# A change to a kernel

A Trainium2 kernel in raw Bass for eight cores. Each change is traced through the code before it is run; then its result is given, and at the end why.

## The inputs

The reference program's inputs, by name, type and shape, before any split over the cores:

~~~text
x: float32 [32, 64, 128]
ctx_1024: float32 [32, 1601, 128]
L0_xattn_Wq: float32 [128, 128]
L0_xattn_bq: float32 [128]
L0_xattn_Wk: float32 [128, 128]
L0_xattn_bk: float32 [128]
L0_xattn_Wv: float32 [128, 128]
L0_xattn_bv: float32 [128]
L0_xattn_Wo: float32 [128, 128]
L0_attn_w_qkv: float32 [128, 384]
L0_attn_b_qkv: float32 [384]
L0_attn_a_q: float32 [8, 16]
L0_attn_b_q: float32 [16, 8]
L0_attn_a_v: float32 [8, 16]
L0_attn_b_v: float32 [16, 8]
L0_attn_w_proj: float32 [128, 128]
L0_attn_b_proj: float32 [128]
L0_ffn_gate_w: float32 [8, 128]
L0_ffn_w1: float32 [8, 512, 128]
L0_ffn_w2: float32 [8, 128, 512]
L0_ffn_w3: float32 [8, 512, 128]
~~~

## The kernel

This version passes the check below. Parts that the changes do not touch are left out, as marked.

~~~python
from contextlib import ExitStack
import concourse.bass as bass
from concourse import mybir
import numpy as np
F32 = mybir.dt.float32
BF16 = mybir.dt.bfloat16
U32 = mybir.dt.uint32
I32 = mybir.dt.int32
ALU = mybir.AluOpType
ACT = mybir.ActivationFunctionType
AX = mybir.AxisListType
CORES = 8
B_ALL, N, C = 32, 64, 128
B = B_ALL // CORES
M = 1601
H, D = 16, 8
T = B * N
TILES = T // 128
PAIRS = H // 2
GROUPS = 2
GP = PAIRS // GROUPS
MT = -(-M // 128)
MPAD = MT * 128
LAST_ROWS = M - 128 * (MT - 1)
K_PART = [0, 1, 2, 0, 1, 0]
Q_PART = [0, 0, 0, 1, 1, 2]
SLOTS = len(K_PART)
ROWS = SLOTS * 2 * D
CUTS = [(0, 402), (402, 400), (802, 400), (1202, 399)]
NCUT = len(CUTS)
UC = GP * NCUT
# ... lines 32 to 42 stand in the diff
KMID_AT_FIRST = {(0, 8): 0, (0, 11): 1, (1, 1): 2, (1, 4): 3}
K1_MID_AT = {2: 0, 3: 1, 4: 2, 5: 3}
V_AT = {2: 0, 4: 1, 6: 2, 8: 3}
L_AT = {(0, 1, 10): 0, (1, 1, 10): 1, (1, 1, 12): 2, (2, 0, 2): 3}
SUMS_AT = {6: 0, 8: 1}
S2_BANKS = 3
QST_AT = 3
# ... lines 50 to 57 stand in the diff
EXPERTS, HID = 8, 512
HT = HID // 128
EPS = 1e-5
ROOT_BITS = float(0x5f3759df)
ROOT_STEPS = 3
ROOT_OPS = 2 + 3 * ROOT_STEPS - 1
SCALE = float(D) ** -0.5
LORA = 2.0
R = 16
BLOCKS = 4
N_FILLS = 6
WARM = 40
ONES_TWICE = 1.0019378662109375
HG = H // BLOCKS
SUM_ROWS = [16 + n % 16 for n in range(32)]
STAGES = ["turn", "q", "k", "v", "s0", "s1", "w0", "w1", "values", "project", "turn again", "gate"]
STAGE = {name: n for n, name in enumerate(STAGES)}
A_FROM = GROUPS * (B // TILES) + 1
STAGE_AT = {"turn": 10, "q": 12, "k": 13, "v": 16, "s0": 18, "s1": 20, "w0": 24, "w1": 25, "values": 27, "project": 29}
READ_LAG = 1
SHARED = STAGES[:5]
OWN_BANK = {"s1": 2, "w0": 0, "w1": 1, "values": 2, "project": 0, "turn again": 1, "gate": 0}
NORM_AT = {1: (0, 4), 2: (31, 32)}
EXP_AT = {"s0": 20, "s1": 22}
SUM_AT = {"s0": 21, "s1": 23}
EARLY_EXPERTS = 8
JOBS = [(e, (0,)) for e in range(EARLY_EXPERTS)] + [(e, (0, 1)) for e in range(EARLY_EXPERTS, EXPERTS)]
JOBS += [(e, (1,)) for e in range(EARLY_EXPERTS)]
UNITS = [(j, at) for j, (e, tiles) in enumerate(JOBS) for at in range(0, HT, HT // len(tiles))]
LAST_UNIT = [max(n for n, (jj, _) in enumerate(UNITS) if jj == j) for j in range(len(JOBS))]
FIRST = [("ident", 128), ("WqT0", 128), ("WkT0", 128), ("bq0", 1), ("bk0", 1), ("block_heads", 2 * GROUPS)]
BASE = [("WqT", C), ("WkT", C), ("bq", 1), ("bk", 1), ("head_rows", 2)]
CROSS = [("WvT", C), ("WoT", C), ("bv", 128), ("WoP", GROUPS * 2 * C)]
SELF = [("wqT", C), ("wvT", C), ("head_block", 128), ("Wp", C), ("WpP", GROUPS * C), ("sbv", 128),
        ("wk", HG * 128), ("sbk", HG), ("sbq", 2), ("gateT", EXPERTS), ("iota", EXPERTS), ("bp", C)]
LORAS = [("aqT", C), ("bbq", C), ("avT", C), ("bbv", C)]
def width(pack):
    return sum(w for _, w in pack)
def column(pack, name):
    at = 0
    for n, w in pack:
        if n == name:
            return slice(at, at + w)
        at += w
INS = {
    "x": (T, C), "ctxT": (B, C, M), "first": (128, width(FIRST)), "base": (128, width(BASE)),
    "cross": (128, width(CROSS)),
    "self": (128, width(SELF)), "lora": (R, width(LORAS)),
    "W1T": (C, EXPERTS, HID), "W3T": (C, EXPERTS, HID), "W2T": (128, EXPERTS, HT, C),
}
def neighbour(b, g, k):
    return divmod(GROUPS * b + g + k, GROUPS)
def k_at(b, g, m):
    return (K_AT if b else K_AT_FIRST).get((g, m)) if b + 2 < B else None
# ... lines 112 to 131 stand in the diff
    return max((i + 1 for i in range(n) if s1_bank(i) == bank), default=0)
def uses():
    out = [("m", 0, 0)]
    for b in range(B):
        for g in range(GROUPS):
            for s in range(MT):
                if (c := k_at(b, g, s)) is not None:
# ... lines 139 to 145 stand in the diff
                if (b, g, s) in L_AT:
                    out.append(("l", 0, L_AT[b, g, s]))
                out += [("a", 0, STAGE[n]) for n in SHARED if STAGE_AT[n] == MT * (GROUPS * b + g - A_FROM) + s]
    out.append(("y", B - 1, 0))
    return out
ORDER = uses()
IN_FRONT = [("k0", 0, 0), ("k0", 0, 1), ("k", 0, 0), ("k", 0, 1), ("k0", 0, 2), ("k", 0, 2), ("k0", 0, 3), ("k", 0, 3)]
IN_FRONT += [("k", 1, c) for c in range(NCUT)] + [("v", 0, 0), ("m", 0, 0)] + [("v", 0, c) for c in range(1, NV)]
IN_RING = [u for u in IN_FRONT if u[0] != "m"]
USE = {u: n for n, u in enumerate(IN_FRONT + [u for u in ORDER if u[0] != "a" and u not in IN_FRONT])}
def front_bank(kind, b, c):
    return 3 + IN_RING.index((kind, b, c)) % 3
def perceiver(nc, t, out):
    ctx = ExitStack()
    def sb(name, shape, dt=F32, where=ctx):
        return where.enter_context(nc.sbuf_tensor(name, shape, dt))
    def sem(name):
        return ctx.enter_context(nc.semaphore(name))
    def wait(eng, s, v):
        if v > 0:
            eng.wait_ge(s, v)
    def unit(b, g):
        return GROUPS * b + g
    def there(b, g=0):
        return 0 <= b < B
    def late(b, g, m):
        return MT * (unit(b, g) - A_FROM) + m
    def stage_at(tile, lag=0):
        for name, at in STAGE_AT.items():
            if at + lag == tile:
                return name
    def norm_tiles(n):
        return range(TILES) if n == 0 else [(n - 1) // 2]
    def norm_columns(n):
        tiles = norm_tiles(n)
# ... lines 181 to 183 left out
    with ctx:
# ... lines 185 to 232 left out
        V2 = sb("V2", [128, B, PAIRS, 32])
# ... lines 234 to 250 left out
        Qst = sb("Qst", [128, B, GROUPS, GP, 128], BF16, where=early)
        Kst = sb("Kst", [128, 2, PAIRS, MPAD], BF16, where=early)
        V = sb("V", [128, 2, MT, PAIRS, 32], where=early)
        P = sb("P", [128, P_SLOTS, 512], where=early)
# ... lines 255 to 289 left out
        ctx_in = [sem(f"ctx_in{n}") for n in range(B)]
# ... lines 291 to 365 left out
        def a_read(k, name):
            return {
                "turn": (ln_ev, 2 * k + 2), "q": (q2_done, k + 1), "k": (k2_done, 2 * k + 2), "v": (v2_done, 2 * k + 2),
                "s0": (c_sub, 2 * k + 1), "s1": (c_sub, 2 * k + 2), "w0": (c_trv, 2 * k + 1), "w1": (c_trv, 2 * k + 2),
                "values": (c_o, k + 1), "project": (x2_done, k + 1), "turn again": (ln_ev, 2 * k + 3),
# ... lines 371 to 381 left out
                eng.wait_ge(root, done + 3 * step + 4)
                eng.tensor_tensor(y, y, t, ALU.mult).then_inc(root if step < ROOT_STEPS - 1 else ln_stat, 1)
            eng.wait_ge(ln_stat, 4 * n + 3)
        block = ctx.enter_context(nc.Block())
        @block.sync
        def _(sp):
            sp.dma_start(x_all[:], t["x"].rearrange("(n p) c -> p n c", p=128)).then_inc(x_in, 16)
            for h, (at, w) in enumerate(HALF):
                sp.dma_start(ctx_of[0][:, at:at + w], t["ctxT"][0, :, at:at + w]).then_inc(ctx0_in[h], 16)
                if h == 0:
                    sp.dma_start(base[:], t["base"]).then_inc(base_in, 16)
            sp.dma_start(ctx_of[1], t["ctxT"][1]).then_inc(ctx_in[1], 16)
            sp.dma_start(cross[:], t["cross"]).then_inc(cross_in, 16)
            def group_rows(g):
                return slice(C // GROUPS * g, C // GROUPS * (g + 1))
            def q_slots():
                for s in range(SLOTS):
                    sp.dma_start(Qall[s:ROWS:SLOTS, :, :], qparts[:, Q_PART[s], :]).then_inc(qall_in, 16)
            def k_slots(b, g, parts=(0, 1, 2)):
                for s in range(SLOTS):
                    if K_PART[s] in parts:
                        sp.dma_start(Kst[s:ROWS:SLOTS, b % 2, GP * g:GP * g + GP, 0:M],
                                     Kpart[group_rows(g), b % 2, K_PART[s], :]).then_inc(kst_in[b % 2][g], 16)
            def k_stack(b):
                sp.wait_ge(klo_done, NCUT * (b + 1))
                for g in range(GROUPS):
                    sp.wait_ge(s2_done, MT * (unit(b - 2, g) + 1))
                    k_slots(b, g)
            sp.wait_ge(split, 4)
            q_slots()
            sp.wait_ge(khi1_done, NCUT)
            k_slots(0, 0, (0,))
            sp.wait_ge(kmid_done, NCUT)
            k_slots(0, 0, (1,))
# ... lines 416 to 424 stand in the diff
            k_slots(1, 0, (2,))
            k_slots(1, 1)
            for done in ones_made:
                sp.wait_ge(done, 1)
            sp.dma_start(Kst[96:99, 1, :, :], Kst[96:99, 0, :, :]).then_inc(ones_in, 16)
            sp.dma_start(selfw[:], t["self"]).then_inc(self_in, 16)
            sp.dma_start(lora[:], t["lora"]).then_inc(self_in, 16)
            sp.wait_ge(bank_full, 1 + USE["v", 0, NV - 1])
            sp.dma_start(ctx_of[3], t["ctxT"][3]).then_inc(ctx_in[3], 16)
            k_stack(2)
            sp.wait_ge(s2_done, MT + 1)
            sp.dma_start(W3T[:], t["W3T"]).then_inc(ffn_in, 16)
            k_stack(3)
            sp.wait_ge(bank_full, 1 + USE["v", 2, NV - 1])
            sp.dma_start(W1T[:], t["W1T"]).then_inc(ffn_in, 16)
            sp.wait_ge(bank_full, 1 + USE["v", B - 1, NV - 1])
            sp.wait_ge(qst_done, GROUPS * B)
            sp.dma_start(W2T[:], t["W2T"]).then_inc(ffn_in, 16)
            for k in range(TILES):
                sp.wait_ge(y_done, 1 + max(j for j, (e, tiles) in enumerate(JOBS) if k in tiles))
                sp.dma_start(out[128 * k:128 * k + 128], x_all[:, k, :]).then_inc(o_out, 16)
            sp.wait_ge(o_out, 16 * TILES)
        @block.gpsimd
        def _(pool):
            fills = [(Kst[0:96, n, :, M:MPAD], 0.0) for n in range(2)]
            fills += [(V[:, n, :, :, 16:32], 1.0) for n in range(2)]
            fills += [(lwq[:].rearrange("p a b c -> p (a b c)"), 0.0), (V2[:].rearrange("p a b c -> p (a b c)"), 0.0)]
            for n, (rows, value) in enumerate(fills):
                nc.gpsimd.memset(rows, value).then_inc(pads, 1)
                pool.wait_ge(pads, n + 1)
            nc.gpsimd.memset(ones_rows(0, 1), ONES_TWICE).then_inc(ones_made[1], 1)
            pool.wait_ge(ones_made[1], 1)
            def k_low(b, c):
                at, w = CUTS[c]
# ... lines 459 to 475 left out
            def divide(b, g):
                u = unit(b, g)
# ... lines 478 to 511 left out
            for b in range(B):
                for c in range(NCUT):
                    if b + 2 < B:
# ... lines 515 to 517 left out
                    if b + 2 < B:
                        k_low(b + 2, c)
                if b == B // TILES:
                    inverse_deviations(pool, 1)
                if b == B - 1:
# ... lines 523 to 525 left out
            divide(B - 1, 1)
# ... lines 527 to 531 left out
        def _(pe):
# ... lines 533 to 539 left out
            def bank(kind, b, c):
# ... lines 541 to 543 left out
                last, bb, cc = ORDER[before]
                if last == "a":
                    pe.wait_ge(*a_read(bb, STAGES[cc]))
# ... lines 547 to 553 left out
                pe.wait_ge(read, of_batch * bb + cc + 1)
            def bank_in_front(kind, b, c):
                before = IN_RING.index((kind, b, c)) - 3
                if before >= 0:
                    last, bb, cc = IN_RING[before]
                    pe.wait_ge({"k0": k0_done, "k": kf_done, "v": v_done}[last], NCUT * bb + cc + 1)
# ... lines 560 to 576 left out
            def v_chunk(b, c):
# ... lines 578 to 584 left out
                for m in range(VT * c, min(VT * c + VT, MT)):
                    w = 128 if m < MT - 1 else LAST_ROWS
# ... lines 587 to 589 left out
            def s1(b, g, n):
                u = unit(b, g)
                j, c = chunk_of(n)
                at, w = CUTS[c]
                number = S1_NUMBER[b, g, n]
                to = ps[:, s1_bank(number), 0:w]
                if b == 0:
                    if n == 0:
                        pe.wait_ge(q0_done, 1)
                    if j == 0:
                        pe.wait_ge(k0_done, c + 1)
                    if number == FIRST_BANKS.index(7):
                        pe.wait_ge(proj_ev, 1)
                    wait(pe, max_done, s1_before(number))
                    block = slice(32 * j, 32 * j + 32)
                    mm(to, Q0[block, g, :], K0[block, at:at + w], start=True, stop=True).then_inc(s1_done, 1)
                    return
                if n == 0:
                    pe.wait_ge(qst_done, u + 1)
                    pe.wait_ge(kst_in[b % 2][g], 16 * SLOTS * (b // 2 + 1))
                wait(pe, max_done, s1_before(number))
                mm(to, Qst[0:ROWS, b, g, j, :], Kst[0:ROWS, b % 2, GP * g + j, at:at + w],
                   start=True, stop=True).then_inc(s1_done, 1)
            def max_to_rows(b, g):
                if b or g:
                    bank("m", b, g)
                pe.wait_ge(nm_chain, 5 * unit(b, g) + 5)
# ... lines 617 to 619 left out
            def s2(b, g, m):
                u = unit(b, g)
# ... lines 622 to 630 left out
                n = MT * u + m
# ... lines 632 to 637 left out
            def av(b, g, m):
                u = unit(b, g)
                if m == 0:
                    pe.wait_ge(v_done, NV * (b + 1))
                    wait(pe, o_read, u)
                    if u == 0:
                        pe.wait_ge(max_done, s1_before(len(S1_NUMBER), 6))
                n = MT * u + m
                pe.wait_ge(exp_done, n + 1)
                w = 128 if m < MT - 1 else LAST_ROWS
                for j in range(GP):
                    last = mm(psO[32 * j:32 * j + 32, 0:128], V[0:w, b % 2, m, GP * g + j, :],
                              P[0:w, n % P_SLOTS, 128 * j:128 * j + 128], start=(m == 0), stop=(m == MT - 1))
                last.then_inc(av_done, 1)
            def project_out(b):
                bank("y", b, 0)
                pe.wait_ge(norm_done, unit(b, 1) + 1)
# ... lines 655 to 665 left out
            def first_s1(g, c):
                for n in range(GP * c, GP * c + GP):
                    s1(0, g, n)
# ... lines 669 to 678 left out
            first_k_chunk(2)
            k_chunk(0, 2)
            first_s1(0, 2)
            first_k_chunk(3)
            k_chunk(0, 3)
            first_s1(0, 3)
            for c in range(NCUT):
                k_chunk(1, c)
            v_chunk(0, 0)
            pe.wait_ge(made, 2)
            max_to_rows(0, 0)
            first_s1(1, 0)
            v_chunk(0, 1)
            v_chunk(0, 2)
            first_s1(1, 1)
            v_chunk(0, 3)
            pe.wait_ge(pads, N_FILLS)
            def into_projections(part):
                bank("l", 0, part)
                if part == 0:
                    mm(psM[:, 0:128], of_cross("bv"), of_cross("WoT"), start=True, stop=True)
                    pe.wait_ge(self_in, 16 * 2)
                    mm(psM[:, 128:256], of_lora("aqT"), of_lora("bbq"), start=True, stop=True)
                    last = mm(psM[:, 256:384], of_lora("avT"), of_lora("bbv"), start=True, stop=True)
                if part == 1:
                    pe.wait_ge(lora_ev, 4)
                    last = mm(psM, of_self("wqT"), lwq[:].rearrange("p a b c -> p (a b c)"), start=True, stop=True)
                if part == 2:
                    mm(psM[:, 0:128], of_self("wvT"), lwv[:], start=True, stop=True)
                    mm(psM[:, 128:256], lwv[:], of_self("sbv"), start=True, stop=True)
                    for a in range(HG):
                        last = mm(psM[:, 256 + 2 * a:258 + 2 * a], lwq[:, a].rearrange("p b c -> p (b c)"),
                                  of_self("sbq"), start=True, stop=True)
                if part == 3:
# ... lines 713 to 739 stand in the diff
                    if (b, g, m) in L_AT:
                        into_projections(L_AT[b, g, m])
                    if name := stage_at(late(b, g, m)):
                        stage(0, name)
            def stage(k, name):
                if k == 0 and name in SHARED:
                    bank("a", 0, STAGE[name])
                elif k == 0:
                    before = [n for n in STAGES[:STAGE[name]] if OWN_BANK.get(n) == OWN_BANK[name]]
                    pe.wait_ge(*(a_read(0, before[-1]) if before else (max_done, len(S1_NUMBER))))
                elif STAGE[name] < 2:
                    pe.wait_ge(max_done, len(S1_NUMBER))
                    pe.wait_ge(x1_done, B)
                else:
                    pe.wait_ge(*a_read(k, STAGES[STAGE[name] - 2]))
                to = a_bank(k, name)
                tokens = slice(128 * k, 128 * k + 128)
                if name == "turn":
                    turn_tiles(2 * k + 1, to)
                elif name in ("q", "k"):
                    pe.wait_ge(ln_ev, 2 * k + 2)
                    w, done = (Wq2[:], q2_pe) if name == "q" else (of_self("wk"), k2_pe)
                    for a in range(HG):
                        last = mm(to[:, 128 * a:128 * a + 128], w[:, 128 * a:128 * a + 128], xnT[:, tokens],
                                  start=True, stop=True)
                    last.then_inc(done, 1)
                elif name == "v":
                    pe.wait_ge(ln_ev, 2 * k + 2)
                    for e in range(2):
                        at = 128 * k + N * e
                        for h in range(2):
                            last = mm(to[N * h:N * h + N, 64 * e:64 * e + 64], xnT[:, at:at + N], Wv2[:, h, :],
                                      start=True, stop=True)
                    last.then_inc(v2_pe, 1)
                elif name in ("s0", "s1"):
                    pe.wait_ge(q2_done, k + 1)
                    pe.wait_ge(k2_done, 2 * k + 2)
                    for i in range(2):
                        r = 32 * (2 * (name == "s1") + i)
# ... lines 779 to 783 left out
                        if i == 0:
                            last.then_inc(c_half, 1)
                            pe.wait_ge(c_half, 2 * k + (name == "s1") + 1)
# ... lines 787 to 793 left out
                elif name == "values":
# ... lines 795 to 804 left out
                    pe.wait_ge(c_o, k + 1)
                    for g in range(GROUPS):
                        last = mm(to[:, 0:128], O2[:, g, :], WpP[:, g, :], start=(g == 0), stop=(g == GROUPS - 1))
                    last.then_inc(c_y, 1)
                elif name == "turn again":
                    turn_tiles(2 * k + 2, to)
                elif name == "gate":
                    pe.wait_ge(ln_ev, 2 * k + 3)
                    mm(to[:, 0:EXPERTS], xnT[:, tokens], of_self("gateT"), start=True, stop=True).then_inc(g_pe, 1)
            def hidden(n, parts=(0, 1)):
                j, at = UNITS[n]
                e, tiles = JOBS[j]
                pe.wait_ge(ln_ev, 2 * tiles[-1] + 3)
                tokens = slice(128 * tiles[0], 128 * tiles[-1] + 128)
                wait(pe, h_done, n - 1)
                w = 128 * len(tiles)
                for which in parts:
                    W = (W1T, W3T)[which]
                    for i in range(512 // w):
                        m = at + i
                        last = mm(ps[:, 1 + 2 * which + n % 2, w * i:w * i + w], W[:, e, 128 * m:128 * m + 128],
                                  xnT[:, tokens], start=True, stop=True)
                    last.then_inc(h_pe, 1)
            def expert_out(j):
                e, tiles = JOBS[j]
                pe.wait_ge(h_done, LAST_UNIT[j] + 1)
                wait(pe, y_done, j - 1)
                w = 128 * len(tiles)
                for k in range(len(tiles)):
                    for m in range(HT):
                        at = w * m + 128 * k
                        last = mm(ps[:, 5 + j % 2, 128 * k:128 * k + 128], hT[:, j % 2, at:at + 128], W2T[:, e, m, :],
                                  start=(m == 0), stop=(m == HT - 1))
                last.then_inc(y_pe, 1)
            for b in range(B):
# ... lines 840 to 847 stand in the diff
            pe.wait_ge(exp_done, MT * GROUPS * B)
            hidden(0)
            hidden(1, (0,))
            project_out(B - 1)
            hidden(1, (1,))
            pe.wait_ge(o_read, GROUPS * B)
            expert_out(0)
            hidden(2)
            expert_out(1)
            hidden(3, (0,))
            stage(1, "turn")
            for name in ("q", "k", "v"):
                stage(1, name)
            hidden(3, (1,))
            stage(1, "s0")
            expert_out(2)
            stage(1, "s1")
            hidden(4)
            expert_out(3)
            hidden(5, (0,))
            stage(1, "w0")
            stage(1, "w1")
            hidden(5, (1,))
            stage(1, "values")
            expert_out(4)
            stage(1, "project")
            hidden(6)
            expert_out(5)
            hidden(7)
            stage(1, "turn again")
            expert_out(6)
            stage(1, "gate")
            expert_out(7)
            for n in range(EARLY_EXPERTS, len(UNITS)):
                hidden(n)
# ... lines 883 to 887 left out
        def _(act):
# ... lines 889 to 918 left out
            def v_in(b, c):
                n = min(VT, MT - VT * c)
                w = 128 if c < NV - 1 else LAST_ROWS
                act.wait_ge(bank_full, USE["v", b, c] + 1)
                if b >= 2 and c == 0:
                    act.wait_ge(av_done, MT * unit(b - 1, 0))
# ... lines 925 to 927 left out
            def exp(b, g, m):
                u = unit(b, g)
                act.wait_ge(s2_done, MT * u + m + 1)
                n = MT * u + m
                wait(act, av_done, n + 1 - P_SLOTS)
                nc.scalar.activation(P[:, n % P_SLOTS, :], psS2[:, n % S2_BANKS, :], ACT.Exp).then_inc(exp_done, 1)
            def rows(b, g):
                act.wait_ge(bank_full, USE["m", b, g] + 1)
                act.wait_ge(qst_done, unit(b, g) + 1)
                nc.scalar.activation(Qst[96:99, b, g, :, :], psM[96:99, :].rearrange("p (j q) -> p j q", j=GP),
                                     ACT.Copy).then_inc(max_rows, 1)
            def read_out(b, g):
                u = unit(b, g)
                act.wait_ge(av_done, MT * u + MT)
# ... lines 942 to 970 left out
            for c in range(NCUT):
                k_high(1, c)
            def keys(k, tiles):
                act.wait_ge(k2_pe, k + 1)
                for a in tiles:
                    last = nc.scalar.activation(K2[:, a, :], a_bank(k, "k")[:, 128 * a:128 * a + 128], ACT.Identity,
                                                bias=of_self("sbk")[:, a:a + 1])
                last.then_inc(k2_done, 1)
            def read(k, name):
                bank = a_bank(k, name)
                if name == "turn":
                    evacuate(2 * k + 1, bank)
                elif name == "k":
                    keys(k, range(HG // 2))
                elif name == "v":
                    act.wait_ge(v2_pe, k + 1)
                    for h in range(2):
                        nc.scalar.activation(V2[N * h:N * h + N, 2 * k:2 * k + 2, :, D * h:D * h + D],
                                             bank[N * h:N * h + N, 0:128].rearrange("p (b a d) -> p b a d", b=2, d=D),
                                             ACT.Copy).then_inc(v2_done, 1)
                elif name in ("w0", "w1") and k:
                    half = int(name == "w1")
                    act.wait_ge(c_tr, 2 * k + half + 1)
                    nc.scalar.activation(P2T[:, half, :], bank, ACT.Copy).then_inc(c_trv, 1)
                elif name == "values" and k:
                    act.wait_ge(c_av, k + 1)
                    nc.scalar.activation(O2[:].rearrange("p g q -> p (g q)"), bank[:, 0:GROUPS * 128], ACT.Copy)\
                      .then_inc(c_o, 1)
                elif name == "turn again" and k:
                    evacuate(2 * k + 2, bank)
            def weights(n):
                act.wait_ge(c_sub, n + 1)
                nc.scalar.activation(P2[:, n % 2, :], P2[:, n % 2, :], ACT.Exp).then_inc(c_exp, 1)
            for b in range(B):
# ... lines 1005 to 1013 stand in the diff
                            k_middle(1, K1_MID_AT[m])
                        if (c := k_at(b, g, m)) is not None:
                            k_in(b + 2, c)
                        if g == 1 and m in V_AT and b + 1 < B:
                            v_in(b + 1, V_AT[m])
                        if L_AT.get((b, g, m)) == 1:
                            act.wait_ge(bank_full, USE["l", 0, 1] + 1)
                            nc.scalar.activation(Wq2[:], psM, ACT.Copy).then_inc(wq2_done, 1)
                        tile = late(b, g, m)
                        if name := stage_at(tile, READ_LAG):
                            read(0, name)
                        if stage_at(tile, READ_LAG + 1) == "k":
                            keys(0, range(HG // 2, HG))
                        for n, at in enumerate(EXP_AT.values()):
                            if at == tile:
                                weights(n)
            def gate(n):
                act.wait_ge(h_pe, 2 * n + 1)
                wait(act, h_done, n - 1)
                nc.scalar.activation(sil[:, n % 2, :], ps[:, 1 + n % 2, :], ACT.Tanh, scale=0.5).then_inc(h_sil, 1)
            def best(k):
                act.wait_ge(g_chain, 10 * k + 4)
                nc.scalar.activation(tw[:, 1, k:k + 1], tw[:, 0, k:k + 1], ACT.Exp).then_inc(g_exp, 1)
            read_out(B - 1, 1)
            gate(0)
            best(0)
            gate(1)
            gate(2)
            read(1, "turn")
            gate(3)
            read(1, "k")
            keys(1, range(HG // 2, HG))
            read(1, "v")
            weights(2)
# ... lines 1048 to 1052 left out
            read(1, "values")
# ... lines 1054 to 1061 left out
        def _(dve):
# ... lines 1063 to 1120 left out
            def chunk_max(b, g, n):
                j, c = chunk_of(n)
                number = S1_NUMBER[b, g, n]
                dve.wait_ge(s1_done, number + 1)
                v.tensor_reduce(mxc[:, g, j, c:c + 1], ps[:, s1_bank(number), 0:CUTS[c][1]], AX.X, ALU.max)\
                 .then_inc(max_done, 1)
            def split_max(b, g):
                u = unit(b, g)
                dve.wait_ge(max_done, S1_NUMBER[b, g, UC - 1] + 1)
                v.tensor_reduce(nmf[:, g, :], mxc[:, g, :, :], AX.X, ALU.max, negate=True).then_inc(nm_chain, 1)
                dve.wait_ge(nm_chain, 5 * u + 1)
                v.tensor_copy(nmp[:, g, :, 0], nmf[:, g, :]).then_inc(nm_chain, 1)
                dve.wait_ge(nm_chain, 5 * u + 2)
                v.tensor_tensor(nmf[:, g, :], nmf[:, g, :], nmp[:, g, :, 0], ALU.subtract).then_inc(nm_chain, 1)
                dve.wait_ge(nm_chain, 5 * u + 3)
                v.tensor_copy(nmp[:, g, :, 1], nmf[:, g, :]).then_inc(nm_chain, 1)
                dve.wait_ge(nm_chain, 5 * u + 4)
                v.tensor_tensor(nmp[:, g, :, 2], nmf[:, g, :], nmp[:, g, :, 1], ALU.subtract).then_inc(nm_chain, 1)
            def sums_up(b, g, half):
                u = unit(b, g)
                dve.wait_ge(o_read, u + 1)
                if half == 0:
                    v.stream_shuffle(den[:, g, :], O[:, g, :], SUM_ROWS).then_inc(den_done, 1)
                dve.wait_ge(den_done, 3 * u + 1)
                columns = den[:, g, N * half:N * half + N]
                v.reciprocal(columns, columns).then_inc(den_done, 1)
            def residual(b):
                dve.wait_ge(bank_full, USE["y", b, 0] + 1)
                dve.wait_ge(bo_done, 2)
                r = N * (b % 2)
                x = x_all[r:r + N, b // 2, :]
                v.tensor_tensor(x, psM[r:r + N, 0:C], x, ALU.add).then_inc(x1_done, 1)
            first_queries()
            queries()
            for n in range(UC):
                chunk_max(0, 0, n)
# ... lines 1157 to 1163 stand in the diff
                dve.wait_ge(bank_full, USE["l", 0, part] + 1)
                if part == 0:
                    v.tensor_copy(bo[:], psM[:, 0:128]).then_inc(bo_done, 1)
                    v.tensor_tensor(lw[:], psM[:, 128:384].rearrange("p (a c) -> p a c", a=2),
                                    of_self("head_block").unsqueeze(1).broadcast_to((128, 2, 128)), ALU.mult)\
                     .then_inc(lora_ev, 1)
                    dve.wait_ge(bo_done, 1)
                    v.tensor_tensor(x_all[:], x_all[:], bo[:].unsqueeze(1).broadcast_to((128, TILES, C)), ALU.add)\
                     .then_inc(bo_done, 1)
                    dve.wait_ge(lora_ev, 1)
                    v.scalar_tensor_tensor(lwv[:], lw[:, 1, :], LORA, ident, ALU.mult, ALU.add).then_inc(lora_ev, 1)
                    v.scalar_tensor_tensor(lw[:, 0, :], lw[:, 0, :], LORA, ident, ALU.mult, ALU.add).then_inc(lora_ev, 1)
                    dve.wait_ge(lora_ev, 3)
                    v.tensor_copy(lwq[:, :, :, 0:D], lw[:, 0, :].rearrange("p (i a d) -> p a i d", i=BLOCKS, d=D))\
                     .then_inc(lora_ev, 1)
                if part == 2:
                    v.tensor_copy(Wv2[:].rearrange("p h (a d) -> p h a d", d=D),
                                  psM[:, 0:128].rearrange("p (a h d) -> p h a d", h=2, d=D)).then_inc(lora_ev, 1)
                    v.tensor_copy(bv2[:], psM[:, 128:256]).then_inc(lora_ev, 1)
                    v.tensor_scalar(SBQ2[:], psM[:, 256:256 + 2 * HG].rearrange("p (a k) -> p a k", k=2)[:, :, 0], SCALE,
                                    None, ALU.mult).then_inc(lora_ev, 1)
                if part == 3:
                    v.tensor_tensor(bo2[:], psM[:, 0:C], of_self("bp"), ALU.add).then_inc(lora_ev, 1)
            def add_bias(k):
                dve.wait_ge(ln_stat, 4 * (2 * k + 1) + 4)
                v.tensor_tensor(x_all[:, k, :], x_all[:, k, :], bo2[:], ALU.add).then_inc(bo_done, 1)
            def read(k, name):
                bank = a_bank(k, name)
                if name == "q":
                    dve.wait_ge(q2_pe, k + 1)
                    v.scalar_tensor_tensor(Q2[:], bank.rearrange("p (a t) -> p a t", a=HG), SCALE,
                                           SBQ2[:].unsqueeze(2).broadcast_to((128, HG, 128)), ALU.mult, ALU.add)\
                     .then_inc(q2_done, 1)
                elif name in ("s0", "s1"):
                    half = int(name == "s1")
                    n = 2 * k + half
                    dve.wait_ge(c_s, n + 1)
                    scores = bank.rearrange("p (a k) -> p a k", k=N)
                    v.tensor_reduce(nm2[:, half, :], scores, AX.X, ALU.max, negate=True).then_inc(c_max, 1)
                    dve.wait_ge(c_max, n + 1)
                    wait(dve, c_tr, 2 * k)
                    v.tensor_tensor(P2[:, half, :].rearrange("p (a k) -> p a k", k=N), scores,
                                    nm2[:, half, :].unsqueeze(2).broadcast_to((128, 8, N)), ALU.add).then_inc(c_sub, 1)
                elif name in ("w0", "w1") and k == 0:
                    half = int(name == "w1")
                    dve.wait_ge(c_tr, half + 1)
                    v.tensor_copy(P2T[:, half, :], bank).then_inc(c_trv, 1)
                elif name == "turn again" and k == 0:
                    dve.wait_ge(ln_tr, 3)
                    v.tensor_copy(xnT[:, 0:128], bank[:, 0:128]).then_inc(ln_ev, 1)
                elif name == "values" and k == 0:
                    dve.wait_ge(c_av, 1)
                    v.tensor_copy(O2[:].rearrange("p g q -> p (g q)"), bank[:, 0:GROUPS * 128]).then_inc(c_o, 1)
                elif name == "project":
                    dve.wait_ge(c_y, k + 1)
                    dve.wait_ge(bo_done, 3 + k)
                    v.tensor_tensor(x_all[:, k, :], bank[:, 0:C], x_all[:, k, :], ALU.add).then_inc(x2_done, 1)
            def sums(n):
                dve.wait_ge(c_exp, n + 1)
                wait(dve, c_norm, n - 1)
                v.tensor_reduce(den2[:, n % 2, :], P2[:, n % 2, :].rearrange("p (a k) -> p a k", k=N), AX.X, ALU.add)\
                 .then_inc(c_sum, 1)
                dve.wait_ge(c_sum, 2 * n + 1)
                v.reciprocal(den2[:, n % 2, :], den2[:, n % 2, :]).then_inc(c_sum, 1)
            def step(b, g):
                prev = neighbour(b, g, -1)
                todo = s1_chunks(b, g)
                for m in range(MT):
                    tile = late(b, g, m)
# ... lines 1233 to 1242 stand in the diff
                        query_stack(b + 1, g)
                    if (c := k_middle_at(b, g, m)) is not None:
                        k_middle(b + 2, c)
                    if g == 0 and m == Y_AT + 1 and b:
                        residual(b - 1)
                    if L_AT.get((b, g, m), 1) != 1:
                        into_projections(L_AT[b, g, m])
                    for n, at in NORM_AT.items():
                        if at[0] == tile:
                            statistics(n)
                        if at[1] == tile:
                            if n == 2:
                                inverse_deviations(dve, n)
                            norm_rows(n)
                            if n % 2:
                                add_bias((n - 1) // 2)
                    for n, at in enumerate(SUM_AT.values()):
                        if at == tile:
                            sums(n)
            def best_two(k):
                done = 10 * k
                dve.wait_ge(g_pe, k + 1)
                v.tensor_copy(gs[:, k, :], a_bank(k, "gate")[:, 0:EXPERTS]).then_inc(g_chain, 1)
                dve.wait_ge(g_chain, done + 1)
                v.max(top[:, k, :], gs[:, k, :]).then_inc(g_chain, 1)
                dve.wait_ge(g_chain, done + 2)
                v.max_index(topi[:, k, :], top[:, k, :], gs[:, k, :]).then_inc(g_chain, 1)
                dve.wait_ge(g_chain, done + 3)
                v.tensor_copy(topf[:, k, :], topi[:, k, :])
                v.tensor_tensor(tw[:, 0, k:k + 1], top[:, k, 1:2], top[:, k, 0:1], ALU.subtract).then_inc(g_chain, 1)
            def combine(k):
                done = 10 * k
                dve.wait_ge(g_exp, k + 1)
                v.tensor_scalar(tw[:, 2, k:k + 1], tw[:, 1, k:k + 1], 1.0, None, ALU.add).then_inc(g_chain, 1)
                dve.wait_ge(g_chain, done + 5)
# ... lines 1278 to 1281 left out
                for n, c in enumerate((comb, comb2)):
                    last = v.tensor_tensor(c[:, k, :], of_self("iota"), topf[:, k, n:n + 1].broadcast_to((128, EXPERTS)),
# ... lines 1284 to 1303 left out
            def add_expert(j):
# ... lines 1305 to 1307 left out
                for n, k in enumerate(tiles):
                    last = v.scalar_tensor_tensor(x_all[:, k, :], ps[:, 5 + j % 2, 128 * n:128 * n + 128],
                                                  comb[:, k, e:e + 1], x_all[:, k, :], ALU.mult, ALU.add)
                last.then_inc(y_done, 1)
            for b in range(B):
# ... lines 1313 to 1315 left out
            for half in range(2):
                sums_up(B - 1, 1, half)
            best_two(0)
            product(0)
            residual(B - 1)
# ... lines 1321 to 1331 left out
            read(1, "s1")
# ... lines 1333 to 1356 left out
def kernel(**inputs):
# ... lines 1358 to 1405 left out
    ctxT = a["ctx_1024"].reshape(CORES, B, M, C).transpose(0, 1, 3, 2)
# ... lines 1407 to 1417 left out
~~~

## The check

Each version is built for the chip and then run in the instruction-level simulator with its race detector on. The run must end, and the outputs must be finite and agree with the reference within bounds. A version can fail by a data race, a semaphore race, a deadlock, NaN or inf, wrong values, a read of memory that it has not written, or a refusal by the build. The simulator fills memory that was never written with NaN and refuses most reads of bytes that still belong to an earlier tile.

## Change 1, to the kernel above

~~~diff
--- before.py
+++ after.py
@@ -32,11 +32,16 @@
 HALVES = 2
 HC = NCUT // HALVES
 HALF = [(CUTS[HC * h][0], sum(w for _, w in CUTS[HC * h:HC * h + HC])) for h in range(HALVES)]
-S1_AT = [1, 1, 1, 1, 2, 1, 1, 1, 0, 1, 2, 2, 2]
-S1_AHEAD = UC // 2
-S1_AT_LAST = [2, 2, 2, 2, 1, 1, 1, 1, 1, 1, 1, 1, 0]
-S1_AT_FIRST = [0, 3, 0, 3, 2, 0, 1, 1, 1, 1, 1, 2, 1]
-M_AT = 9
+S1_AT = [[0, 2, 0, 2, 0, 2, 0, 2, 0, 0, 0, 0, 0],
+         [0, 0, 2, 2, 2, 2, 2, 2, 2, 2, 0, 1, 1],
+         [1, 2, 1, 2, 1, 2, 1, 2, 2, 1, 1, 1, 1],
+         [1, 2, 1, 2, 2, 1, 2, 1, 1, 1, 1, 2, 1],
+         [1, 1, 1, 2, 1, 1, 2, 1, 1, 2, 1, 2, 2],
+         [1, 1, 1, 1, 2, 1, 1, 1, 0, 1, 2, 2, 2],
+         [2, 2, 1, 1, 1, 1, 0, 0, 0, 0, 0, 0, 0],
+         [0] * 13]
+S1_AHEAD = {1: UC // 2, 2: 0, 3: 2, 4: 4, 5: 6, 6: 8, 7: 8}
+M_AT = [10, 11, 10, 9, 9, 9, 8]
 K_AT = {(0, 0): 0, (0, 4): 1, (0, 8): 2, (1, 0): 3}
 KMID_AT = {(0, 3): 0, (0, 7): 1, (1, 0): 2, (1, 5): 3}
 K_AT_FIRST = {(0, 5): 0, (0, 8): 1, (0, 11): 2, (1, 1): 3}
@@ -50,8 +55,9 @@
 FIRST_BANKS = [0, 1, 2, 6, 7]
 NEXT_BANKS = [0, 1, 2, 6]
 S1_BANKS = [0, 1, 2]
-AV_LAG = 4
-P_SLOTS = AV_LAG + 2
+AV_AT = {5: range(4), 9: range(4, 8), MT + 1: range(8, MT)}
+READ_OUT_AT = 3
+P_SLOTS = 6
 Y_AT = 11
 VT = 4
 NV = -(-MT // VT)
@@ -112,20 +118,22 @@
 def k_middle_at(b, g, m):
     return (KMID_AT if b else KMID_AT_FIRST).get((g, m)) if b + 2 < B else None
 def s1_chunks(b, g):
-    chunks = [(*neighbour(b, g, 1), n) for n in range(S1_AHEAD, UC)]
-    chunks += [(*neighbour(b, g, 2), n) for n in range(S1_AHEAD)]
-    return [(bb, gg, n) if bb < B else None for bb, gg, n in chunks]
+    u = GROUPS * b + g
+    chunks = [(*neighbour(b, g, 1), n) for n in range(S1_AHEAD[u + 1], UC)] if u + 1 in S1_AHEAD else []
+    return chunks + [(*neighbour(b, g, 2), n) for n in range(S1_AHEAD.get(u + 2, 0))]
 def s1_at(b, g):
-    return {(0, 0): S1_AT_FIRST, (B - 1, 0): S1_AT_LAST}.get((b, g), S1_AT)
+    return S1_AT[GROUPS * b + g]
+def m_at(b, g):
+    return M_AT[GROUPS * b + g] if GROUPS * b + g < len(M_AT) else None
 def s1_order():
-    order = [(0, 0, n) for n in range(UC)] + [(0, 1, n) for n in range(S1_AHEAD)]
+    order = [(0, 0, n) for n in range(UC)] + [(0, 1, n) for n in range(S1_AHEAD[1])]
     for b in range(B):
         for g in range(GROUPS):
-            order += [c for c in s1_chunks(b, g) if c]
+            order += s1_chunks(b, g)
     return order
 S1_NUMBER = {c: n for n, c in enumerate(s1_order())}
 def s1_bank(n):
-    banks = FIRST_BANKS if n < UC else NEXT_BANKS if n < UC + S1_AHEAD else S1_BANKS
+    banks = FIRST_BANKS if n < UC else NEXT_BANKS if n < UC + S1_AHEAD[1] else S1_BANKS
     return banks[n % len(banks)]
 def s1_before(n, bank=None):
     bank = s1_bank(n) if bank is None else bank
@@ -139,7 +147,7 @@
                     out.append(("k", b + 2, c))
                 if g == 1 and s in V_AT and b + 1 < B:
                     out.append(("v", b + 1, V_AT[s]))
-                if s == M_AT and (g == 0 or b + 1 < B):
+                if s == m_at(b, g):
                     out.append(("m", b + g, 1 - g))
                 if g == 0 and s == Y_AT and b:
                     out.append(("y", b - 1, 0))
@@ -416,9 +424,9 @@
             sp.wait_ge(klo_done, NCUT)
             k_slots(0, 0, (2,))
             sp.dma_start(ctx_of[2], t["ctxT"][2]).then_inc(ctx_in[2], 16)
+            k_slots(0, 1)
             sp.wait_ge(khi1_done, 2 * NCUT)
             k_slots(1, 0, (0,))
-            k_slots(0, 1)
             sp.wait_ge(kmid_done, 2 * NCUT)
             k_slots(1, 0, (1,))
             sp.wait_ge(klo_done, 2 * NCUT)
@@ -713,27 +721,24 @@
                     pe.wait_ge(lora_ev, 7)
                     last = mm(psM[:, 0:128], bv2[:], of_self("Wp"), start=True, stop=True)
                 last.then_inc(bank_full, 1)
-            def lagging(b, g, m):
-                n = MT * unit(b, g) + m - AV_LAG
-                if n >= 0:
-                    av(*divmod(n // MT, GROUPS), n % MT)
+            def values(b, g, m):
+                for n in AV_AT.get(m, ()):
+                    av(b, g, n)
             def step(b, g):
-                nxt = neighbour(b, g, 1)
+                prev, nxt = neighbour(b, g, -1), neighbour(b, g, 1)
                 todo = s1_chunks(b, g)
                 for m in range(MT):
                     s2(b, g, m)
-                    if m != AV_LAG:
-                        lagging(b, g, m)
                     for _ in range(s1_at(b, g)[m]):
-                        if chunk := todo.pop(0):
-                            s1(*chunk)
+                        s1(*todo.pop(0))
                     if (c := k_at(b, g, m)) is not None:
                         k_chunk(b + 2, c)
                     if g == 1 and m in V_AT and b + 1 < B:
                         v_chunk(b + 1, V_AT[m])
-                    if m == AV_LAG:
-                        lagging(b, g, m)
-                    if m == M_AT and there(*nxt):
+                    if there(*prev):
+                        values(*prev, MT + m)
+                    values(b, g, m)
+                    if m == m_at(b, g):
                         max_to_rows(*nxt)
                     if g == 0 and m == Y_AT and b:
                         project_out(b - 1)
@@ -840,8 +845,7 @@
                 for g in range(GROUPS):
                     step(b, g)
             stage(0, "turn again")
-            for m in range(MT, MT + AV_LAG):
-                lagging(B - 1, 1, m)
+            values(B - 1, 1, MT + 1)
             stage(0, "gate")
             pe.wait_ge(ffn_in, 16 * 3)
             pe.wait_ge(max_done, len(S1_NUMBER))
@@ -1005,9 +1009,9 @@
                 for g in range(GROUPS):
                     for m in range(MT):
                         prev, nxt = neighbour(b, g, -1), neighbour(b, g, 1)
-                        if m == AV_LAG and there(*prev):
+                        if m == READ_OUT_AT and there(*prev):
                             read_out(*prev)
-                        if m == M_AT + 1 and there(*nxt):
+                        if m - 1 == m_at(b, g):
                             rows(*nxt)
                         exp(b, g, m)
                         if (b, g) == (0, 0) and m in K1_MID_AT:
@@ -1157,7 +1161,7 @@
             split_max(0, 0)
             dve.wait_ge(qall_in, 16 * SLOTS)
             query_stack(0, 0)
-            for n in range(S1_AHEAD):
+            for n in range(S1_AHEAD[1]):
                 chunk_max(0, 1, n)
             query_stack(0, 1)
             def into_projections(part):
@@ -1233,10 +1237,10 @@
                     if name := stage_at(tile, READ_LAG):
                         read(0, name)
                     for _ in range(s1_at(b, g)[m]):
-                        if chunk := todo.pop(0):
-                            chunk_max(*chunk)
-                            if chunk[2] == UC - 1:
-                                split_max(*chunk[:2])
+                        chunk = todo.pop(0)
+                        chunk_max(*chunk)
+                        if chunk[2] == UC - 1:
+                            split_max(*chunk[:2])
                     if m in SUMS_AT and there(*prev):
                         sums_up(*prev, SUMS_AT[m])
                     if m == QST_AT and b + 1 < B:
~~~

### Trace

1. Hunks in order.
 - The S1_AT tables become one row per unit, S1_AHEAD becomes a dict, and M_AT becomes a list of seven. These alter the tiles at which s1 is issued, and psM order.
 - AV_LAG is replaced by AV_AT, with READ_OUT_AT = 3 and P_SLOTS = 6 (psO, P, `av_done`, `o_read`).
 - `s1_chunks`, `s1_at`, `m_at`, `s1_order` and `s1_bank` are rewritten (S1_NUMBER).
 - `uses` places "m" by `m_at`.
 - SP moves `k_slots(0, 1)` up (Kst, Kpart, `kst_in[0][1]`).
 - PE `step` uses `values`, and the tail uses `values(B - 1, 1, MT + 1)`.
 - ACT moves `read_out` to m 3 and `rows` to `m - 1 == m_at`.
 - DVE start-up uses S1_AHEAD[1], and its pops are unconditional.

2. Do the counts match the lists? MT = 13 and UC = 16.
 - Unit 0: chunks 8..15 of unit 1 plus 0 of unit 2 = 8; row 0 sums to 8.
 - Unit 1: 16 + 2 = 18; row is 8 twos plus 1, 1 = 18.
 - Unit 2: 14 + 4 = 18; the row sums to 18.
 - Unit 3: 12 + 6; row 18. Unit 4: 10 + 8; row 18.
 - Unit 5: 8 + 8 = 16; row 16. Unit 6: 8 + 0; row 2+2+1+1+1+1 = 8. Unit 7: 0.
 
 The total is 16 + 8 + 8 + 72 + 16 + 8 = 128, every chunk once. No pop meets an empty list and none is left over.

3. PSUM banks for s1. Numbers 0..15 ring over five, 16..23 over [0, 1, 2, 6], and later ones over three. S1_AHEAD[1] = 8 keeps the old boundary at 24. Each s1 has `wait(pe, max_done, s1_before(number))`, which looks up the last earlier holder of that bank, so the ring change is covered. psO shares bank 6: the last such number is 23, and the first av waits `max_done` 24. DVE makes those maxima before its loop.

4. Can `max_to_rows` wait for a maximum whose s1 comes later on PE? The last chunk of unit u+1 falls at:
 - unit 0 m 7, against M_AT 10;
 - unit 1 m 9, against 11;
 - unit 2 m 8, against 10;
 - unit 3 m 7, against 9;
 - unit 4 m 7, against 9;
 - unit 5 m 6, against 9;
 - unit 6 m 5, against 8.
 
 All come earlier. DVE issues the same chunks at the same m and calls `split_max` there.

5. Operands of s1 ahead. Unit 3's chunk 0 now sits at unit 1 m 11 and needs `qst_done` 4; `query_stack(1, 1)` is at unit 1 m 3. Unit 4's chunk 0 is at unit 2 m 9 and needs Kst[0] group 0, whose `k_stack(2)` needs `s2_done` 13. Unit 5's is in unit 3 after 12 chunks (m 8) and needs `s2_done` 26. Unit 6's is in unit 4 m 8 and needs 39. Unit 7's is in unit 5 m 7 and needs 52, the end of unit 3. None needs a later s2 on PE.

6. The mxc and nmp buffers are per g. Ahead chunks of unit u+2 are written in unit u, while `split_max(u)` ran in unit u-1. Its own later `nm_chain` waits prove the mxc read finished. `split_max(u+2)` writes nmp in unit u+1 after waits on s1 results issued after `max_to_rows(u)` in unit u-1. TensorE matmuls complete in program order, as the Trainium skill's TensorE page states, so that chain orders the overwrite.

7. AV batches. av 0..3 come at m 5, 4..7 at m 9, and 8..12 at key 14, reached only by `values(*prev, MT + m)` with m = 1. Keys 13..25 contain neither 5 nor 9, so nothing runs twice. Unit 0 has prev (-1, 1), which `there` rejects. Unit 7's 8..12 come after the loop. All 13 run once, in order, so start at 0 and stop at 12 hold.

8. P and deadlock. Exp n waits `av_done` n - 5.
 - Exp 6 needs av 0 (m 5). Exp 9 needs av 3 (m 5). Exp 10 needs av 4 (m 9). Exp 12 needs av 6.
 - Next unit: exp 0 needs av 7 (m 9). Exp 1 needs av 8, issued at m 1 after s2(1).
 - With three S2 banks, s2(1) needs at most exps of the previous unit, and s2(9) needs only about exp 6 or 7. The lines of s2 itself are left out.
 - av 7 at m 9 needs exp 7, which needs av 1. av 12 at m 1 needs exp 12 of the previous unit.
 
 No cycle appears. Six slots are never exceeded, since the wait is unchanged.

9. psO. ACT `read_out` at m 3 waits `av_done` for all 13; its exps 1 and 2 need av 8 and 9, in the m 1 batch. PE's next av 0 at m 5 waits `o_read` u, so write and read of bank 6 stay apart. DVE `sums_up` at m 6 and 8 follows. O reuse: `read_out` of unit 2 falls in unit 3, after `project_out(0)` in unit 2 m 11 waited `norm_done`, and `av_done` carries that on to ACT.

10. V reuse. `v_in(3, 0)` at unit 5 m 2 waits `av_done` 52; unit 3's last av is at unit 4 m 1. `v_in(2, 0)` at unit 3 m 2 waits 26, met at unit 2 m 1. Unit (b, 0) av 0 waits `v_done`, filled in the unit before.

11. psM order. `uses` lists k, v, m, y, l, a, and PE issues in that order with `values` using psO only.
 - Unit 0: m at 10, then k chunk 2 at 11. `bank` there waits `max_rows`; ACT does `rows` at m 11 before `exp` 11 and `k_in`, needing exp 10, which av 4 at m 9 allows.
 - Unit 1: l at 10, m at 11, rows at m 12, within the loop.
 - Unit 2: m 10, rows 11, y 11.
 - Unit 3: m 9, l 10. Unit 5: m 9, "turn" at late 10.
 - Unit 6: s0 at m 5 is read by DVE at m 6, and m at 8 waits `c_sub`.
 
 For unit 7 `m_at` is None; no comparison matches. ACT and PE agree on `nxt`.

12. Own-bank stages. "s1" at late 20 is unit 6 m 7 and waits `max_done` 128; the last chunk is now at m 5 on both engines. This closes.

13. SP. `k_slots(0, 1)` now follows `khi1_done`, `kmid_done` and `klo_done` at NCUT, so all three parts of batch 0 exist. Its semaphore is its own. The padding memsets are waited for on Pool, by `pads`, before its `split` increments, and SP waits `split` 4 before any slot copy.

14. W3T still waits `s2_done` 14. Q0 and K0 are last read by unit 1's chunks, at unit 0 m 7, before that. What W3T overlays is left out. Whether unprinted lines use AV_LAG is also not visible.

15. Forecast: no failure found. The riskiest access is exp writing P while av runs in batches; `wait(act, av_done, n + 1 - P_SLOTS)` closes it, and the batches at m 5, 9 and 1 release it in time. The version should pass.

Verdict before the run: it passes the check (chance of passing: 87 in 100).

### Result

The version passed the check.

## Why change 1 passed

A near version deadlocked:

~~~text
DeadlockException: Deadlock detected!
simulate(): machine quiescent with 19 timeline(s) still parked — deadlock:
  core 0 I-1261: parked on SemWait { wait: SyncWait { sync_type: semaphore, id: 149, ant_name: Some("max_rows"), wait_mode: sem_ge_imm, wait_value: Some(5), wait_reg: None }, receive_overhead_ns: 12 }
  core 0 I-129: parked on SemWait { wait: SyncWait { sync_type: semaphore, id: 150, ant_name: Some("s2_done"), wait_mode: sem_ge_imm, wait_value: Some(52), wait_reg: None }, receive_overhead_ns: 0 }
[cut]
~~~

From that version to this one:

~~~diff
--- before.py
+++ after.py
@@ -36,5 +36,5 @@
          [0, 0, 2, 2, 2, 2, 2, 2, 2, 2, 0, 1, 1],
          [1, 2, 1, 2, 1, 2, 1, 2, 2, 1, 1, 1, 1],
-         [1, 2, 1, 1, 2, 1, 2, 1, 1, 2, 1, 2, 1],
+         [1, 2, 1, 2, 2, 1, 2, 1, 1, 1, 1, 2, 1],
          [1, 1, 1, 2, 1, 1, 2, 1, 1, 2, 1, 2, 2],
          [1, 1, 1, 1, 2, 1, 1, 1, 0, 1, 2, 2, 2],
@@ -42,5 +42,5 @@
          [0] * 13]
 S1_AHEAD = {1: UC // 2, 2: 0, 3: 2, 4: 4, 5: 6, 6: 8, 7: 8}
-M_AT = [10, 11, 10, 10, 9, 9, 8]
+M_AT = [10, 11, 10, 9, 9, 9, 8]
 K_AT = {(0, 0): 0, (0, 4): 1, (0, 8): 2, (1, 0): 3}
 KMID_AT = {(0, 3): 0, (0, 7): 1, (1, 0): 2, (1, 5): 3}
~~~

The easiest place to break is psM in unit 3, where `L_AT` puts `(1, 1, 10): 1`. PE must get ACT's read of the maxima before it issues that projection: `bank("l", 0, part)` finds `("m", 2, 0)` before it in ORDER and waits `max_rows` 2·2 + 0 + 1 = 5. ACT makes that increment in `rows(2, 0)`, under `if m - 1 == m_at(b, g)`. Still in tile 10, ACT also waits `bank_full` for `USE["l", 0, 1] + 1` before it fills Wq2.

With `M_AT[3]` = 9, `rows` runs in tile 10, ahead of that wait, so both waits are met. With 10, `rows` falls in tile 11, behind ACT's wait for the projection, while PE waits for `rows`. The near version's message shows the wait on `max_rows` 5; that I-1261 is PE's is likely, since it names no engine. The wait on `s2_done` 52 fits SP in `k_stack(3)`, group 1, starved because unit 3 stops before its last tile. ACT's own park is likely in the cut part.

The changed S1_AT row moves unit 4's last chunk from tile 8 to 7; tile 8 would also precede 9. The kernel before the change used `M_AT = 9` throughout. The rule comes from the code: each engine issues its own stream in order, and these two waits must not cross.

The trace in hindsight. The forecast was right, but its reasons do not close the decisive risk. Step 11 reached the place and wrote "Unit 3: m 9, l 10", yet never compared ACT's `rows` with ACT's `bank_full` wait for projection part 1 in the same tile; it gave a tile for ACT's `rows` only in units 0, 1 and 2. Step 15 named the P ring as riskiest instead. Recounted: 128 chunks, last-chunk tiles 7, 9, 8, 7, 7, 6, 5, and the waits 13, 26, 39, 52. Steps 6, 8 and 14 lean on left-out lines. The pass settles for the simulator the S2 pacing, the W3T overlay and leftover AV_LAG names; nothing was run on a chip.

To carry over. When a per-unit table moves one use of a shared PSUM bank, check at each unit that the reader's release of that use stands, in the reader's own stream, before its wait for the bank's next use, including when both fall in one tile.
